# A change to a kernel

A Trainium2 kernel in raw Bass. Each change is traced through the code before it is run; then its result is given, and at the end why.

## The inputs

The reference program's inputs, by name, type and shape:

~~~text
L0_attn_x: float32 [16, 256, 128]
L0_attn_W_q: float32 [128, 1024]
L0_attn_W_k: float32 [128, 1024]
L0_attn_W_v: float32 [128, 1024]
L0_attn_W_o: float32 [1024, 128]
L0_ffn_router_w: float32 [128, 8]
L0_ffn_router_b: float32 [8]
L0_ffn_W1: float32 [8, 128, 64]
L0_ffn_b1: float32 [8, 64]
L0_ffn_W2: float32 [8, 64, 128]
L0_ffn_b2: float32 [8, 128]
L1_attn_W_qkv: float32 [128, 384]
L1_attn_b_qkv: float32 [384]
L1_attn_W_out: float32 [128, 128]
L1_attn_b_out: float32 [128]
L1_attn_rel_emb_k: float32 [129, 8]
L1_attn_rel_emb_v: float32 [129, 8]
L1_ffn_router_w: float32 [128, 8]
L1_ffn_w0_kernel: float32 [8, 128, 688]
L1_ffn_w1_kernel: float32 [8, 128, 688]
L1_ffn_wo_kernel: float32 [8, 688, 128]
~~~

## The kernel

This version passes the check below. Parts that the changes do not touch are left out, as marked.

~~~python
import concourse.bass as bass
from concourse import mybir
from contextlib import ExitStack
F32 = mybir.dt.float32
BF16 = mybir.dt.bfloat16
U32 = mybir.dt.uint32
I32 = mybir.dt.int32
ALU = mybir.AluOpType
ACT = mybir.ActivationFunctionType
AX = mybir.AxisListType
P = 128
B, T, D = 16, 256, 128
NT = B * T // P
TPG = 4
NG = NT // TPG
# ... lines 16 to 18 left out
PAIRS = H0 // 2
# ... lines 20 to 31 left out
    def sb(self, name, shape, dt=F32):
        return self.ctx.enter_context(self.nc.sbuf_tensor(name, shape, dt))
# ... lines 34 to 43 left out
def up(n):
    return max(n, 0) if isinstance(n, int) else n
# ... lines 46 to 49 left out
def constants(nc, ident, mask, iota_e, ltri, ones_bf, group_base, one, load, loaded):
    with Pool(nc) as m:
# ... lines 52 to 54 left out
        with nc.Block() as block:
# ... lines 56 to 60 left out
            def _(pool):
                nc.gpsimd.memset(ident[:, :], 0.0).then_inc(cs, 1)
                nc.gpsimd.memset(mask[:, :], 1.0).then_inc(cs, 1)
# ... lines 64 to 67 left out
                nc.gpsimd.iota(io_g[:, :], pattern=[[CAP, NG], [0, TPG]], base=TIE * ET, channel_multiplier=0).then_inc(cs, 1)
# ... lines 69 to 72 left out
                nc.gpsimd.affine_select(out=mask[:, 0:T], in_=mask[:, 0:T], compare_op=ALU.is_ge, fill=0.0,
                                        base=0, pattern=[[1, T]], channel_multiplier=-1).then_inc(cs, 1)
                nc.gpsimd.affine_select(out=mask[:, T:T + P], in_=mask[:, T:T + P], compare_op=ALU.is_ge, fill=0.0,
# ... lines 76 to 80 left out
def norm_stage(nc, x_all, xn_all, xnT_all, ident, router, logits, tag, loaded=None, loads=0):
    with Pool(nc) as m:
# ... lines 83 to 100 left out
        with nc.Block() as block:
            @block.vector
            def _(v):
# ... lines 104 to 115 left out
                done(nc.vector.tensor_tensor(rstd[:, :], mean[:, :], mean[:, :], ALU.mult))
                done(nc.vector.tensor_scalar(rstd[:, :], rstd[:, :], 0.25, EPS, ALU.mult, ALU.add))
                done(nc.vector.tensor_tensor(mean[:, :], stats[:, :, 2], stats[:, :, 5], ALU.add))
                done(nc.vector.tensor_scalar(mean[:, :], mean[:, :], 1.0 / D, None, ALU.mult))
                nc.vector.tensor_tensor(rstd[:, :], rstd[:, :], mean[:, :], ALU.add).then_inc(var_ready, 1)
                done(nc.vector.tensor_tensor(mean2[:, :], stats[:, :, 1], stats[:, :, 4], ALU.add))
                done(nc.vector.tensor_scalar(mean2[:, :], mean2[:, :], 0.5, None, ALU.mult))
                v.wait_ge(std_ready, 1)
                done(nc.vector.reciprocal(rstd[:, :], rstd[:, :]))
                def group(half):
                    g = half * 2
                    for i in range(2):
# ... lines 128 to 130 left out
                        for j in range(TPG):
                            t = (g + i) * TPG + j
                            ins = nc.vector.tensor_scalar(xn[i][:, j, :], x_all[:, bass.ds(t, 1), :],
                                                          mean2[:, bass.ds(t, 1)], rstd[:, bass.ds(t, 1)],
                                                          ALU.subtract, ALU.mult)
# ... lines 136 to 139 left out
                rolled(v, NG // 2, group)
                v.wait_ge(lg_kept, NG)
            @block.scalar
            def _(a):
                a.wait_ge(var_ready, 1)
                nc.scalar.activation(rstd[:, :], rstd[:, :], ACT.Sqrt).then_inc(std_ready, 1)
                def group(half):
                    g = half * 2
                    for i in range(2):
                        a.wait_ge(xT_done, g + i + 1)
                        a.wait_ge(xT_kept, g)
                        nc.scalar.activation(xT[i][:, :], ps_t[i][:, :], ACT.Copy).then_inc(xT_ready, 1)
                rolled(a, NG // 2, group)
                a.wait_ge(xT_ready, NG)
            @block.tensor
            def _(pe):
# ... lines 156 to 171 left out
                rolled(pe, NG // 2, group)
            @block.gpsimd
            def _(pool):
# ... lines 175 to 183 left out
                rolled(pool, NG // 2, group)
                pool.wait_ge(xT_kept, NG)
                if xn_all is not None:
                    pool.wait_ge(xn_kept, NG)
# ... lines 188 to 191 left out
def top2_steps(nc, v, done, soft, iota_e, m, tag, exp_start, exp_done):
# ... lines 193 to 199 left out
    done(nc.vector.tensor_tensor(soft[:, :, :], soft[:, :, :], bc(mx[:, :], 2, E), ALU.mult))
    picks = []
    rest = soft
    for k in range(2):
# ... lines 204 to 209 left out
        done(nc.vector.tensor_scalar(cand[:, :, :], hot[:, :, :], -16.0, None, ALU.mult))
# ... lines 211 to 215 left out
        if k == 0:
            rest = m.sb(tag + "rest", shape)
            done(nc.vector.tensor_tensor(cand[:, :, :], soft[:, :, :], hot[:, :, :], ALU.mult))
            done(nc.vector.tensor_tensor(rest[:, :, :], soft[:, :, :], cand[:, :, :], ALU.subtract))
    return picks
def ffn0_stage(nc, x_all, xnT_all, logits, router_b, W1, b1, W2, b2, ident, iota_e, attn_load, attn_loaded, load_tables):
    with Pool(nc) as m:
# ... lines 223 to 250 left out
        y_added = m.sem("f0y_added")
        with nc.Block() as block:
# ... lines 253 to 264 left out
            def _(v):
# ... lines 266 to 274 left out
                done(nc.vector.tensor_tensor(g1[:, :], g1[:, :], den[:, :], ALU.mult))
                done(nc.vector.tensor_tensor(g2[:, :], g2[:, :], den[:, :], ALU.mult))
                done(nc.vector.tensor_tensor(hot1[:, :, :], hot1[:, :, :], bc(g1[:, :], 2, E), ALU.mult))
                done(nc.vector.tensor_tensor(hot2[:, :, :], hot2[:, :, :], bc(g2[:, :], 2, E), ALU.mult))
                nc.vector.tensor_tensor(wt[:, :, :], hot1[:, :, :], hot2[:, :, :], ALU.add).then_inc(wt_ready, 1)
                def group(g):
                    for c in range(FC0):
                        v.wait_ge(h_ready, g * FC0 + c + 1)
                        v.wait_ge(w_done, g * FC0 + c + 1)
                        nc.vector.tensor_tensor(hw[:, c, :], h[:, c, :], ps_w[c % 2][:, :], ALU.mult).then_inc(hw_ready, 1)
                    v.wait_ge(y_done, g + 1)
                    xs = x_all[:, bass.ds(g * TPG, TPG), :]
                    nc.vector.tensor_tensor(xs, xs, ps_y[:, :, :], ALU.add).then_inc(y_added, 1)
                rolled(v, NG, group)
                v.wait_ge(y_added, NG)
            @block.scalar
            def _(a):
# ... lines 292 to 295 left out
                def group(g):
                    a.wait_ge(w_done, g * FC0)
                    nc.scalar.activation(wx[:, :, :, :], bc(wt[:, bass.ds(g * TPG, TPG), :], 3, FF0 // E), ACT.Copy).then_inc(wx_ready, 1)
                    a.wait_ge(wT_done, g + 1)
                    nc.scalar.activation(wT[:, :], ps_t[0:E, :], ACT.Copy).then_inc(wT_ready, 1)
# ... lines 301 to 304 left out
                rolled(a, NG, group)
            @block.tensor
            def _(pe):
# ... lines 308 to 313 left out
                def group(g, last=False):
# ... lines 315 to 319 left out
                        if c >= 2:
                            pe.wait_ge(hw_ready, up(g * FC0 + c - 1))
                        for j in range(TPG):
                            gates = wx[:, j, c * EPC:(c + 1) * EPC, :].rearrange("p e f -> p (e f)")
                            ins = nc.tensor.transpose(ps_w[c % 2][:, j * P:(j + 1) * P], gates, ident[:, :])
                        ins.then_inc(w_done, 1)
                    if not last:
                        hidden(g + 1)
                    pe.wait_ge(wT_ready, g + 1)
                    pe.wait_ge(hw_ready, (g + 1) * FC0)
                    pe.wait_ge(y_added, g)
                    for j in range(TPG):
                        for c in range(FC0):
                            nc.tensor.matmul(ps_y[:, j, :], hw[:, c, j * P:(j + 1) * P], w2[:, c, :],
                                             start=(c == 0), stop=False)
                        ins = nc.tensor.matmul(ps_y[:, j, :], wT[:, j * P:(j + 1) * P], b2s[:, :], start=False, stop=True)
                    ins.then_inc(y_done, 1)
                hidden(0)
                rolled(pe, NG - 1, group)
                group(NG - 1, last=True)
CAP = (int(2.0 * GT / E) + 3) // 4 * 4
HID = int(8.0 * D) * 2 // 3
HID = HID + (8 - HID) % 8
HC = -(-HID // P)
SLOTS = E * NG * CAP
ET = NG * CAP
DROPPED = float(2 * SLOTS)
BELOW = 104.0
TIE = 16
def attn0_stage(nc, a, x_all, xnT_all, xn_all, w_in, w_out, loaded, mask, one, zeros, ident, router, iota_e, ltri, ones_bf,
                group_base, gates, slot_ids, send_ids, sent, tin, front, bias_q, bias_k, bias_v, rel_st, tabs, pick, fold):
    HB = T + P
    LAST = B - 1
    NSTEPS, GSTEPS = 9, 13
    slots, skew, rv_dram = a["slots"], a["skew"], a["rv_table"]
# ... lines 355 to 363 stand in the diff
        xn = [m.sb(f"n1xn{i}", [P, 2, D]) for i in range(2)]
        xT = [m.sb(f"n1xT{i}", [P, T]) for i in range(2)]
        lg = m.sb("g1lg", [P, TPG, E])
        mx = m.sb("g1mx", [P, TPG])
        cand = [m.sb(f"g1cand{k}", [P, TPG, E]) for k in range(2)]
        rest = m.sb("g1rest", [P, TPG, E])
        idx = [m.sb(f"g1idx{k}", [P, TPG]) for k in range(2)]
        hot = [m.sb(f"g1hot{k}", [P, TPG, E], BF16) for k in range(2)]
        kept = [m.sb(f"g1kept{k}", [P, TPG, E], BF16) for k in range(2)]
        place = [m.sb(f"g1place{k}", [P, TPG, E]) for k in range(2)]
        pk = [m.sb(f"g1pk{k}", [P, TPG, E]) for k in range(2)]
        pos = [m.sb(f"g1pos{k}", [P, TPG]) for k in range(2)]
        slot = [m.sb(f"g1slot{k}", [P, TPG]) for k in range(2)]
        real = [m.sb(f"g1real{k}", [P, TPG]) for k in range(2)]
        gone = [m.sb(f"g1gone{k}", [P, TPG]) for k in range(2)]
        d_all = m.sb("g1d", [P, NT, E])
        m2_all = m.sb("g1m2", [P, NT])
        flat = m.sb("g1flat", [P, 2, NT])
        esum = m.sb("g1esum", [P, NT])
        rpad = m.sb("t1rpad", [HD, 2, BAND])
        rlow = m.sb("t1rlow", [HD, 2, BAND])
        rparts = [m.sb(f"t1parts{i}", [HD, 2, BAND], BF16) for i in range(PARTS)]
        rvd = m.sb("t1rvd", [1, TAB, HD])
        pool_taker = m.sb("a0pool_taker", [P, 2 * NG])
        taker = m.sb("a0taker", [1, 1])
        ps_qk = m.ps("a0ps_qk", (P, 2, T))
        ps_v = m.ps("a0ps_v", (P, 2, P))
        ps_A = [m.ps(f"a0ps_A{i}") for i in range(2)]
        ps_M = [m.ps(f"a0ps_M{i}") for i in range(2)]
        ps_o = m.ps("a0ps_o")
        ps_g = m.ps("a0ps_g", (P, 512))
        ps_y = ps_g[:, 0:2 * D].rearrange("p (j d) -> p j d", j=2)
        ps_t = ps_g[:, 0:T]
        ps_l = ps_g[:, T:T + 2 * E].rearrange("p (j e) -> p j e", j=2)
        ps_p = [ps_g[:, T + (k + 1) * TPG * E:T + (k + 2) * TPG * E].rearrange("p (q e) -> p q e", q=TPG) for k in range(2)]
# ... lines 399 to 401 left out
        v_done, v_ready = m.sem("a0v_done"), m.sem("a0v_ready")
        A_done, A_ready = m.sem("a0A_done"), m.sem("a0A_ready")
        M_done, M_ready = m.sem("a0M_done"), m.sem("a0M_ready")
        o_done, o_ready = m.sem("a0o_done"), m.sem("a0o_ready")
        y_done, y_added = m.sem("a0y_done"), m.sem("a0y_added")
# ... lines 407 to 410 left out
        gate_step = m.sem("g1step")
# ... lines 412 to 418 left out
        def groups(eng, batch):
            def pair(G):
                for bb in range(2):
                    batch(G * 2 + bb, bb, not isinstance(G, int) or G * 2 + bb > 0, G - 1, not isinstance(G, int) or G > 0)
            pair(0)
            pair(1)
            with eng.Fori(2, NG - 1) as G:
                pair(G)
            pair(NG - 1)
        with nc.Block() as block:
            @block.sync
            def _(sp):
# ... lines 431 to 449 left out
                sp.dma_start(xnT_all[:, B * T:(B + 2) * T], xnT_all[:, 0:2 * T]).then_inc(to, 16)
# ... lines 451 to 453 left out
            def _(pool):
                def copy_x(b):
                    if b > 1:
                        pool.wait_ge(v_done, (b - 1) * PAIRS)
                    nc.gpsimd.tensor_copy(xb[b % 2][:, :], xnT_all[:, b * T:(b + 1) * T]).then_inc(xb_ready, 1)
                def scatter_group(g, k):
                    pool.wait_ge(ids_ready[k], g + 1)
                    nc.gpsimd.tensor_tensor(pool_taker[:, 2 * g + k:2 * g + k + 1], one[:, :], one[:, :], ALU.mult)
# ... lines 462 to 466 left out
                    row = TAB - 1 if n == 0 else 0
                    if n == 1:
                        pool.wait_ge(listed, 16)
                    nc.gpsimd.tensor_tensor(rvd[:, :, :], tin.rv[:, :, :], tin.rv[:, row:row + 1, :].to_broadcast([1, TAB, HD]),
                                            ALU.subtract).then_inc(pool_made, 1)
                nc.gpsimd.memset(pick[:, :], 1.0).then_inc(pool_made, 1)
                pool.wait_ge(pool_made, 3)
                nc.gpsimd.affine_select(out=pick[:, :], in_=pick[:, :], compare_op=ALU.is_ge, fill=0.0,
                                        base=-(GI - 1) * HD, pattern=[[HD, GI]], channel_multiplier=1).then_inc(pool_made, 1)
                pool.wait_ge(pool_made, 4)
                nc.gpsimd.affine_select(out=pick[:, :], in_=pick[:, :], compare_op=ALU.is_ge, fill=0.0,
                                        base=GI * HD - 1, pattern=[[-HD, GI]], channel_multiplier=-1).then_inc(pool_made, 1)
                pool.wait_ge(zeroed, 16 * CLEARS)
                for b in range(1, B):
                    if b < LAST:
                        copy_x(b + 1)
                    if b % 2 == 0 and b >= 4:
                        scatter_group(b // 2 - 2, 1)
                    if b % 2 == 1 and b >= 3:
                        scatter_group(b // 2 - 1, 0)
                pool.wait_ge(pool_made, 5)
            @block.tensor
            def _(pe):
                def project_qk(b, p):
                    for i in range(2):
                        ins = nc.tensor.matmul(ps_qk[:, i, :], w_in[:, i, p * P:(p + 1) * P], xnT_all[:, bass.ds(b * T, T)],
                                               start=True, stop=True)
                    ins.then_inc(qk_done, 1)
                def scores(b, p):
                    pe.wait_ge(qk_ready, b * PAIRS + p + 1)
                    for h in range(2):
                        r = slice(h * DK, (h + 1) * DK)
                        nc.tensor.matmul(ps_A[h][:, 0:T], qk[r, 1, 0:P], qk[r, 0, :], start=True, stop=True)
                        nc.tensor.matmul(ps_A[h][:, T:HB], qk[r, 1, P:T], qk[r, 0, P:T],
# ... lines 501 to 506 stand in the diff
                    ins.then_inc(v_done, 1)
# ... lines 508 to 526 stand in the diff
                    if not isinstance(b, int) or b > 0:
                        pe.wait_ge(lg_kept, b)
                    for j in range(2):
                        for p in range(PAIRS):
                            ins = nc.tensor.matmul(ps_y[:, j, :], oT[:, p, j * P:(j + 1) * P], w_out[:, p, :],
                                                   start=(p == 0), stop=(p == PAIRS - 1))
                    ins.then_inc(y_done, 1)
                def transposes(b, bb):
                    pe.wait_ge(xn_ready, b + 1)
                    for j in range(2):
                        ins = nc.tensor.transpose(ps_t[:, j * P:(j + 1) * P], xn[bb][:, j, :], ident[:, :])
                    ins.then_inc(xT_done, 1)
                def route(b, bb):
                    pe.wait_ge(xnT_kept, b + 1)
                    for j in range(2):
                        ins = nc.tensor.matmul(ps_l[:, j, :], xT[bb][:, j * P:(j + 1) * P], router[:, :], start=True, stop=True)
                    ins.then_inc(lg_done, 1)
                def positions(g, k):
                    if k == 0:
                        pe.wait_ge(gate_step, g * GSTEPS + GSTEPS)
                    else:
                        pe.wait_ge(kept_ready[0], g + 1)
                    ins = nc.tensor.matmul(ps_p[k], ltri[:, :], hot[k][:, :, :], start=True, stop=False)
                    for r in range(1, TPG):
                        ins = nc.tensor.matmul(ps_p[k][:, r:TPG, :], ones_bf[:, :], hot[k][:, 0:TPG - r, :], start=False,
                                               stop=(k == 0 and r == TPG - 1))
                    if k == 1:
                        for r in range(TPG):
                            ins = nc.tensor.matmul(ps_p[k], ones_bf[:, :], kept[0][:, r:r + 1, :].to_broadcast([P, TPG, E]), start=False,
                                                   stop=(r == TPG - 1))
                    ins.then_inc(place_done[k], 1)
# ... lines 558 to 568 stand in the diff
                        if gating and bb == 1 and p == 5:
                            positions(g, 1)
                        if behind and p == 6:
                            if gating and bb == 1:
                                pe.wait_ge(placed[1], g + 1)
# ... lines 574 to 587 stand in the diff
                positions(NG - 1, 0)
                positions(NG - 1, 1)
            @block.scalar
            def _(act):
                nc.scalar.sem_inc(o_ready, 1)
# ... lines 593 to 601 stand in the diff
                        act.wait_ge(y_done, b)
                    nc.scalar.activation(oT[:, p, :], ps_o[:, 0:T], ACT.Copy).then_inc(o_ready, 1)
                def root(b):
                    act.wait_ge(var_ready, b + 1)
                    nc.scalar.activation(var[:, :], var[:, :], ACT.Sqrt).then_inc(std_ready, 1)
                def keep_xT(b, bb):
                    act.wait_ge(xT_done, b + 1)
                    nc.scalar.activation(xT[bb][:, :], ps_t, ACT.Copy)
                    nc.scalar.activation(xnT_all[:, bass.ds(b * T, T)], ps_t, ACT.Copy).then_inc(xnT_kept, 1)
                def batch(b, bb, behind, g, gating):
                    n = b * PAIRS
# ... lines 613 to 629 stand in the diff
                act.wait_ge(gate_step, NG * GSTEPS)
                nc.scalar.activation(d_all[:, :, :], d_all[:, :, :], ACT.Exp).then_inc(exp_done, 1)
                nc.scalar.activation(m2_all[:, :], m2_all[:, :], ACT.Exp).then_inc(exp_done, 1)
            @block.vector
            def _(v):
                def mask_A(n):
# ... lines 636 to 645 stand in the diff
                    nc.vector.tensor_tensor(xs, xs, ps_y, ALU.add).then_inc(y_added, 1)
                def moments(b):
                    s = b * NSTEPS
                    v.wait_ge(y_added, b + 1)
                    nc.vector.memset(taker[:, :], 0.0)
                    for j in range(2):
                        nc.vector.bn_stats(stats[:, j:j + 1, :], x_all[:, bass.ds(b * 2 + j, 1), :]).then_inc(norm_step, 1)
                    v.wait_ge(norm_step, s + 2)
                    nc.vector.tensor_tensor(dif[:, :], stats[:, :, 1], stats[:, :, 4], ALU.subtract).then_inc(norm_step, 1)
                    nc.vector.tensor_tensor(m2[:, :], stats[:, :, 2], stats[:, :, 5], ALU.add).then_inc(norm_step, 1)
                    nc.vector.tensor_tensor(tot[:, :], stats[:, :, 1], stats[:, :, 4], ALU.add).then_inc(norm_step, 1)
                    v.wait_ge(norm_step, s + 5)
                    nc.vector.scalar_tensor_tensor(out=var[:, :], in0=dif[:, :], scalar=0.25, in1=dif[:, :],
                                                   op0=ALU.mult, op1=ALU.mult).then_inc(norm_step, 1)
                    nc.vector.tensor_scalar(mean[:, :], tot[:, :], 0.5, None, ALU.mult).then_inc(norm_step, 1)
                    nc.vector.tensor_scalar(m2[:, :], m2[:, :], 1.0 / D, EPS, ALU.mult, ALU.add).then_inc(norm_step, 1)
                    v.wait_ge(norm_step, s + 8)
                    nc.vector.tensor_tensor(var[:, :], var[:, :], m2[:, :], ALU.add).then_inc(var_ready, 1)
                def normalise(b, bb):
                    s = b * NSTEPS
                    v.wait_ge(std_ready, b + 1)
                    nc.vector.reciprocal(rstd[:, :], var[:, :]).then_inc(norm_step, 1)
                    v.wait_ge(norm_step, s + 9)
                    for j in range(2):
                        ins = nc.vector.tensor_scalar(xn[bb][:, j, :], x_all[:, bass.ds(b * 2 + j, 1), :], mean[:, j:j + 1], rstd[:, j:j + 1],
                                                      ALU.subtract, ALU.mult)
                    ins.then_inc(xn_ready, 1)
                    for j in range(2):
                        nc.vector.tensor_scalar(xn_all[:, bass.ds(b * 2 + j, 1), :], x_all[:, bass.ds(b * 2 + j, 1), :], mean[:, j:j + 1],
                                                rstd[:, j:j + 1], ALU.subtract, ALU.mult)
                def keep_logits(b, bb):
                    v.wait_ge(lg_done, b + 1)
                    nc.vector.tensor_copy(lg[:, 2 * bb:2 * bb + 2, :], ps_l).then_inc(lg_kept, 1)
                def step(g, n, ins):
                    ins.then_inc(gate_step, 1)
                    v.wait_ge(gate_step, g * GSTEPS + n)
                def first_choice(g, part):
                    d = d_all[:, bass.ds(g * TPG, TPG), :]
                    if part == 0:
                        v.wait_ge(lg_kept, g * 2 + 2)
                        step(g, 1, nc.vector.reduce_max(mx[:, :], lg[:, :, :], AX.X))
                        step(g, 2, nc.vector.tensor_tensor(d, lg[:, :, :], bc(mx[:, :], 2, E), ALU.subtract))
                        step(g, 3, nc.vector.tensor_scalar(d, d, -BELOW, None, ALU.max))
                        step(g, 4, nc.vector.tensor_scalar(cand[0][:, :, :], d, 0.0, -float(TIE), ALU.is_equal, ALU.mult))
                        step(g, 5, nc.vector.tensor_tensor(cand[0][:, :, :], cand[0][:, :, :], bc(iota_e[:, :], 1, TPG), ALU.add))
                    else:
                        step(g, 6, nc.vector.tensor_reduce(idx[0][:, :], cand[0][:, :, :], AX.X, ALU.min))
                        step(g, 7, nc.vector.tensor_tensor(hot[0][:, :, :], cand[0][:, :, :], bc(idx[0][:, :], 2, E), ALU.is_equal))
                        step(g, 8, nc.vector.scalar_tensor_tensor(out=rest[:, :, :], in0=hot[0][:, :, :], scalar=-BELOW, in1=d,
                                                                  op0=ALU.mult, op1=ALU.add))
                def second_choice(g):
                    most = m2_all[:, bass.ds(g * TPG, TPG)]
                    step(g, 9, nc.vector.reduce_max(most, rest[:, :, :], AX.X))
                    step(g, 10, nc.vector.tensor_tensor(cand[1][:, :, :], rest[:, :, :], bc(most, 2, E), ALU.is_equal))
                    step(g, 11, nc.vector.scalar_tensor_tensor(out=cand[1][:, :, :], in0=cand[1][:, :, :], scalar=-float(TIE),
                                                               in1=bc(iota_e[:, :], 1, TPG), op0=ALU.mult, op1=ALU.add))
                    step(g, 12, nc.vector.tensor_reduce(idx[1][:, :], cand[1][:, :, :], AX.X, ALU.min))
                    step(g, 13, nc.vector.tensor_tensor(hot[1][:, :, :], cand[1][:, :, :], bc(idx[1][:, :], 2, E), ALU.is_equal))
                def keep_places(g, k):
# ... lines 705 to 707 left out
                    nc.vector.scalar_tensor_tensor(out=kept[k][:, :, :], in0=place[k][:, :, :], scalar=float(CAP), in1=hot[k][:, :, :],
                                                   op0=ALU.is_lt, op1=ALU.mult).then_inc(kept_ready[k], 1)
                def sums(g, k):
                    s = g * 7
                    v.wait_ge(kept_ready[k], g + 1)
                    nc.vector.tensor_tensor(pk[k][:, :, :], place[k][:, :, :], kept[k][:, :, :], ALU.mult).then_inc(id_step[k], 1)
# ... lines 714 to 716 left out
                def make_ids(g, k):
# ... lines 718 to 720 left out
                    nc.vector.scalar_tensor_tensor(out=slot[k][:, :], in0=idx[k][:, :], scalar=float(ET), in1=pos[k][:, :],
                                                   op0=ALU.mult, op1=ALU.add).then_inc(id_step[k], 1)
                    nc.vector.tensor_scalar(gone[k][:, :], flat[:, k, t], -DROPPED, DROPPED, ALU.mult, ALU.add).then_inc(id_step[k], 1)
# ... lines 724 to 726 left out
                    nc.vector.tensor_tensor(real[k][:, :], slot[k][:, :], flat[:, k, t], ALU.mult).then_inc(id_step[k], 1)
# ... lines 728 to 733 left out
                def tables(part):
                    rk, bq, bv, edge_v, e = tin.rk, tin.bq, tin.bv, tin.edge_v, NREL - 1
                    if part == 0:
                        v.wait_ge(tin.loaded, 16 * tin.LOADS)
                        nc.vector.tensor_scalar(bias_q[:, :], bq[:, 0:1], float(HD) ** -0.5, None, ALU.mult)
                        nc.vector.tensor_copy(bias_k[:, :], bq[:, 1:2])
                        tstep(1, nc.vector.tensor_scalar(rpad[:, 0, REL - 1:BAND], rk[:, :], rk[:, e:e + 1], None, ALU.subtract))
                        tstep(2, nc.vector.tensor_scalar(rpad[:, 1, 0:NREL], rk[:, :], rk[:, 0:1], None, ALU.subtract))
                    if part == 1:
                        tstep(3, nc.vector.tensor_copy(rpad[:, 0, 0:REL - 1], rpad[:, 0, REL - 1:REL].to_broadcast([HD, REL - 1])))
                        tstep(4, nc.vector.tensor_copy(rpad[:, 1, NREL:BAND], rpad[:, 1, NREL - 1:NREL].to_broadcast([HD, REL - 1])))
                        tstep(5, nc.vector.tensor_copy(rparts[0][:, :, :], rpad[:, :, :]))
                    if part == 2:
                        tstep(6, nc.vector.tensor_tensor(rlow[:, :, :], rpad[:, :, :], rparts[0][:, :, :], ALU.subtract))
                        tstep(7, nc.vector.tensor_copy(rparts[1][:, :, :], rlow[:, :, :]))
                    if part == 3:
                        tstep(8, nc.vector.tensor_tensor(rlow[:, :, :], rlow[:, :, :], rparts[1][:, :, :], ALU.subtract))
                        nc.vector.tensor_copy(rparts[2][:, :, :], rlow[:, :, :]).then_inc(made, 1)
                    if part == 4:
                        for n in range(2):
                            nc.vector.tensor_tensor(bias_v[:, n, :, :], bv[:, :].rearrange("p (h d) -> p h d", h=H1),
                                                    bc(edge_v[:, n, :], 1, H1), ALU.add)
                        tstep(9, nc.vector.memset(fold[:, :, :], 0.0))
                    if part == 5:
                        for q in range(QUAD):
                            ins = nc.vector.tensor_reduce(fold[:, q, q * HD:(q + 1) * HD],
                                                          ident[:, :].rearrange("p (r d) -> p d r", d=HD), AX.X, ALU.add)
                        ins.then_inc(made, 1)
                def batch(b, bb, behind, g, gating):
                    for p in range(PAIRS):
                        mask_A(b * PAIRS + p)
                        if not behind:
                            tables(p)
                        older = gating and (not isinstance(b, int) or b > 3)
                        if p == 0:
                            if behind and (not isinstance(b, int) or b > 1):
                                keep_logits(b - 2, bb)
                            if bb == 0 and older:
                                make_ids(g - 1, 1)
# ... lines 773 to 784 stand in the diff
                            if bb == 1 and gating:
                                keep_places(g, 0)
                            if behind:
                                normalise(b - 1, 1 - bb)
                        if p == 5 and bb == 1 and gating:
                            sums(g, 0)
                            keep_places(g, 1)
                        if p == 6 and bb == 1 and gating:
# ... lines 793 to 799 stand in the diff
                keep_logits(LAST - 1, 0)
                make_ids(g - 1, 1)
                add_y(LAST)
                moments(LAST)
                normalise(LAST, LAST % 2)
                keep_logits(LAST, 1)
                first_choice(g, 0)
                first_choice(g, 1)
                second_choice(g)
                keep_places(g, 0)
                sums(g, 0)
                keep_places(g, 1)
                make_ids(g, 0)
                sums(g, 1)
                make_ids(g, 1)
                v.wait_ge(exp_done, 2)
                nc.vector.reduce_sum(esum[:, :], d_all[:, :, :], AX.X).then_inc(gate_end, 1)
                v.wait_ge(gate_end, 1)
                nc.vector.reciprocal(esum[:, :], esum[:, :]).then_inc(gate_end, 1)
                v.wait_ge(gate_end, 2)
                nc.vector.tensor_tensor(gates[:, 0, :], esum[:, :], flat[:, 0, :], ALU.mult).then_inc(gate_end, 1)
                nc.vector.tensor_tensor(m2_all[:, :], m2_all[:, :], esum[:, :], ALU.mult).then_inc(gate_end, 1)
                v.wait_ge(gate_end, 4)
                nc.vector.tensor_tensor(gates[:, 1, :], m2_all[:, :], flat[:, 1, :], ALU.mult)
def hrows(c):
    return min(P, HID - c * P)
ZW = 16
ZP = SLOTS // P * ZW // (2 * (P - 1))
CLEARS = D // ZW + 2 * 8 // ZP
def clear_dram(sp, zeros, slots_dram, skew, zeroed):
    for z in range(D // ZW):
        sp.dma_start(slots_dram.rearrange("(p s) d -> p s d", p=P)[:, :, z * ZW:(z + 1) * ZW],
                     zeros[:, :, :]).then_inc(zeroed, 16)
    some = zeros[:, :, :].rearrange("p a b -> p (a b)")[:, 0:ZP * 2 * (P - 1)].rearrange("p (n c) -> p n c", n=ZP)
    for p in range(0, HP, ZP):
        sp.dma_start(skew[0][:, p:p + ZP, 2 * BAND:2 * PITCH], some).then_inc(zeroed, 16)
        sp.dma_start(skew[1][:, p:p + ZP, 0:2 * (P - 1)], some).then_inc(zeroed, 16)
def ffn1_stage(nc, w0_d, w1_d, wo_d, slots_dram, eo_dram, xn_all, send_ids, sent, ident, x_all, b_out, xnT_all, front, parts, one, bias_q, bias_k):
    GH = NG // 2
    N = GH * CAP
    PAIRS1 = 2 * E // 2
    with Pool(nc) as m:
# ... lines 842 to 852 left out
        ps_o = [m.ps(f"f1ps_o{i}", (P, GH, D)) for i in range(2)]
# ... lines 854 to 864 left out
        with nc.Block() as block:
            @block.sync
            def _(sp):
                def experts(half, r):
# ... lines 869 to 877 left out
                    if half == 0 and isinstance(r, int):
# ... lines 879 to 904 left out
            def _(pe):
# ... lines 906 to 911 left out
                def step(R, i, last=False):
# ... lines 913 to 924 left out
                    if isinstance(R, int) and q == 1:
                        pe.wait_ge(front.sm["qk_ready"], 2)
                    for s in range(GH):
                        for c in range(HC):
                            n = hrows(c)
                            ins = nc.tensor.matmul(ps_o[i][:, s, :], hid[0:n, c, s * P:(s + 1) * P], wo[i][0:n, c, :],
# ... lines 931 to 936 left out
                for n in range(2):
                    multiply_qk(nc, front, ps_o[n][:, :, :].rearrange("p (w j) d -> p w (j d)", w=2), xnT_all, n)
# ... lines 939 to 943 left out
            def _(a):
                def keep_T(R, i):
                    a.wait_ge(xT_done, R * 2 + i + 1)
                    nc.scalar.activation(xT[i][:, :], ps_t[i][:, :], ACT.Copy).then_inc(xT_ready, 1)
                def step(R, i, last=False):
# ... lines 949 to 958 left out
                    nc.scalar.activation(eo[i][:, :, :], ps_o[i][:, :, :], ACT.Copy).then_inc(o_ready, 1)
                def pair(R):
                    for i in range(2):
                        step(R, i)
                        if isinstance(R, int) and i == 0:
                            keep_qk(nc, a, front, ps_o[1][:, :, :].rearrange("p (w j) d -> p w (j d)", w=2), bias_q, bias_k, 1)
                keep_qk(nc, a, front, ps_o[0][:, :, :].rearrange("p (w j) d -> p w (j d)", w=2), bias_q, bias_k, 0)
# ... lines 966 to 970 left out
            def _(v):
                def pair(R):
                    for i in range(2):
                        q = R * 2 + i
                        for u in range(HC):
# ... lines 976 to 978 left out
                            nc.vector.tensor_tensor(hid[0:n, u, :], ge[0:n, u % 2, :], ps_b[u % 2][0:n, :], ALU.mult).then_inc(hid_ready, 1)
# ... lines 980 to 1001 left out
class Attn1Front:
    def __init__(self, m):
# ... lines 1004 to 1009 left out
        names = ("loaded xb_ready qk_done qk_ready split parts_out stacked0 stacked1 v_done v_ready R_done R_ready "
                 "S_done S_ready P_ready T_done Ta_ready Tv_ready X_done X_ready c_done cT_ready rrep_ready "
                 "rdT_done rdT_ready y_done y_added pool_step vec_step cleared ids_ready rows_in first_added combined").split()
# ... lines 1013 to 1018 left out
        ins = nc.tensor.matmul(ps_p[:, w, :], front.w_in[:, w, :], xnT_all[:, bass.ds(n * T, T)], start=True, stop=True)
# ... lines 1020 to 1026 left out
def split_qk(ops, eng, front, one, n, free, count):
# ... lines 1028 to 1031 left out
    for k in range(PARTS):
        ins = ops.tensor_tensor(prt[:, k, :, :], src[:, :, :], bc(one[:, :].to_broadcast([P, T]), 1, 2), ALU.mult)
# ... lines 1034 to 1081 left out
def attn1_stage(nc, front, x_all, xnT_all, a, gates, slot_ids, ident, one, bias_q, bias_k, bias_v, rel_st, tabs, pick, fold):
    skew, parts = a["skew"], a["parts"]
    S2 = 2 * B
    LAG = 2
    RING = 4
    with Pool(nc) as m:
# ... lines 1088 to 1118 left out
        def steps(eng, step):
            for i in range(4):
                step(0, i)
            with eng.Fori(1, B // 2) as r:
# ... lines 1123 to 1132 left out
        def tiles_behind(r, i):
            return 2 if not isinstance(r, int) else i
        with nc.Block() as block:
            @block.tensor
            def _(pe):
                def project_qk(n):
                    pe.wait_ge(sm["v_ready"], up(n - 1))
# ... lines 1140 to 1170 left out
                def rel_values(s, b, it, k):
                    pe.wait_ge(sm["X_ready"], up(s * 4 + k - 1))
                    if k == 1:
                        pe.wait_ge(sm["v_ready"], b + 1)
# ... lines 1175 to 1185 left out
                def weigh(s, b, it, q):
                    if q == 0:
                        pe.wait_ge(sm["rdT_ready"], s + 1)
                        pe.wait_ge(sm["v_ready"], b + 1)
# ... lines 1190 to 1201 left out
                def reciprocals(s):
                    pe.wait_ge(sm["rrep_ready"], s + 1)
                    pe.wait_ge(sm["y_added"], s)
# ... lines 1205 to 1208 left out
                def step(r, i):
# ... lines 1210 to 1213 left out
                    behind = tiles_behind(r, i)
                    prev_b = r * 2 + par - (1 if it == 0 else 0)
                    for hp in range(HP):
# ... lines 1217 to 1222 left out
                        elif behind >= 1:
# ... lines 1224 to 1226 left out
                        if behind >= 2 and hp == 1:
                            project_out(s - 2)
                        if behind >= 1:
# ... lines 1230 to 1248 left out
                for k in range(4):
                    rel_values(last, B - 1, 1, k)
                for q in range(QUAD):
                    weigh(last, B - 1, 1, q)
# ... lines 1253 to 1255 left out
            def _(act):
                def keep_R(s, hp):
# ... lines 1258 to 1260 left out
                    nc.scalar.activation(Rt[:, hp, :, :], ps_R[:, :, :].rearrange("p n c -> p c n"), ACT.Copy).then_inc(sm["R_ready"], 1)
# ... lines 1262 to 1266 left out
                def keep_rdT(s):
                    act.wait_ge(sm["rdT_done"], s + 1)
                    act.wait_ge(sm["cT_ready"], s)
                    nc.scalar.activation(rdT[:, :], rdT_ps, ACT.Copy).then_inc(sm["rdT_ready"], 1)
                def keep_T(s, it, k):
                    act.wait_ge(sm["T_done"], s * HP + k + 1)
                    act.wait_ge(sm["c_done"], up(s - 1))
                    nc.scalar.activation(PT[it][:, :, 2 * k:2 * k + 2, :].rearrange("p j h i -> p h j i"), ps_T[k % 2][:, :, :, :],
                                         ACT.Copy).then_inc(sm["Ta_ready"], 1)
                def step(r, i):
                    s = r * 4 + i
                    it, par = tile_of(i)
                    behind = tiles_behind(r, i)
                    for hp in range(HP):
                        keep_R(s + 1, hp)
                        exponentials(s, it, hp)
                        if hp % 2 == 0:
                            if hp >= LAG:
                                keep_T(s, it, hp - LAG)
                            elif behind >= 1:
                                keep_T(s - 1, 1 - it, hp + HP - LAG)
                        if behind >= 1 and hp == 2:
# ... lines 1289 to 1297 left out
            def _(v):
                def keep_v(n):
                    v.wait_ge(sm["v_done"], n + 1)
                    v.wait_ge(sm["c_done"], n * 2)
                    for tile in range(2):
                        to = vx[:, tile, :, :, :].rearrange("p j (g q) c -> p j g q c", q=QUAD)
                        src = ps_p[:, 0, :].rearrange("p (j g q d) -> p j g q d", j=2, q=QUAD, d=HD)
                        bias = bias_v[:, tile, :, :].rearrange("p (g q) d -> p g q d", q=QUAD)
                        for q in range(QUAD):
                            ins = nc.vector.tensor_tensor(to[:, :, :, q, q * HD:(q + 1) * HD], src[:, :, :, q, :],
                                                          bc(bias[:, :, q, :], 1, 2), ALU.add)
                    ins.then_inc(sm["v_ready"], 1)
# ... lines 1310 to 1322 left out
                def pick_diagonal(s, k):
# ... lines 1324 to 1326 left out
                    nc.vector.tensor_tensor(out, ps_X[k % 2], bc(bc(pick[:, :], 1, H1), 1, 2), ALU.mult).then_inc(sm["X_ready"], 1)
                def divide(s):
# ... lines 1329 to 1331 left out
                    nc.vector.tensor_tensor(cT[:, :], ctx_ps, rdT[:, :], ALU.mult).then_inc(sm["cT_ready"], 1)
                def add_y(s):
                    v.wait_ge(sm["y_done"], s + 1)
                    xs = x_all[:, bass.ds(s, 1), :]
                    nc.vector.tensor_tensor(xs, xs, y_ps.unsqueeze(1), ALU.add).then_inc(sm["y_added"], 1)
                def combine(s):
                    v.wait_ge(sm["rows_in"], (s + 1) * 32)
                    v.wait_ge(sm["y_added"], s + 1)
                    xs = x_all[:, bass.ds(s, 1), :]
                    for k in range(2):
                        if k == 1:
                            v.wait_ge(sm["first_added"], s + 1)
                        nc.vector.scalar_tensor_tensor(out=xs, in0=rows[:, k:k + 1, :], scalar=gates[:, k, bass.ds(s, 1)], in1=xs,
                                                       op0=ALU.mult, op1=ALU.add).then_inc(sm["first_added" if k == 0 else "combined"], 1)
# ... lines 1346 to 1356 left out
                def step(r, i):
                    s = r * 4 + i
                    it, par = tile_of(i)
                    behind = tiles_behind(r, i)
                    for hp in range(HP):
                        add_scores(r, i, hp)
                        if hp == 0:
                            if behind >= 2:
                                divide(s - 2)
                            if it == 1:
                                keep_v(r * 2 + par)
                        if hp == 1 and behind >= 1:
                            invert(s - 1, 1 - it)
                        if hp % 2 == 1:
                            if hp >= LAG:
                                keep_T(s, it, hp - LAG)
                            elif behind >= 1:
                                keep_T(s - 1, 1 - it, hp + HP - LAG)
                        if hp == 1 and behind >= 2:
                            add_y(s - 2)
                        if behind >= 1 and 3 <= hp < 7:
                            pick_diagonal(s - 1, hp - 3)
                        if hp == 7 and behind >= 2:
# ... lines 1380 to 1395 left out
                v.wait_ge(sm["combined"], 2 * B)
            @block.gpsimd
            def _(pool):
# ... lines 1399 to 1401 left out
                def gather(s):
# ... lines 1403 to 1405 left out
                    nc.gpsimd.tensor_tensor(pool_taker[:, :], one[:, :], one[:, :], ALU.mult)
# ... lines 1407 to 1425 left out
            def _(sp):
# ... lines 1427 to 1466 left out
                sp.wait_ge(stacked[0], (B // 2 + 1) * STACK)
                sp.wait_ge(sm["parts_out"], (B + 2) * 16)
                for q in range(QUARTERS - 1):
                    sp.wait_ge(skew_in[q], (2 * B + 1) * 16)
                sp.wait_ge(skew_out[3], (2 * B + 1) * 16)
# ... lines 1472 to 1479 left out
def program(nc, a):
    with Pool(nc) as m:
# ... lines 1482 to 1489 left out
        xnT_all = m.sb("xnT_all", [P, (B + 2) * T])
# ... lines 1491 to 1500 left out
        with Pool(nc) as t:
# ... lines 1502 to 1508 left out
            with Pool(nc) as g:
                mask = g.sb("mask", [P, T + P])
# ... lines 1511 to 1515 left out
                w_out0 = g.sb("a0w_out", [P, PAIRS, D])
                w_loaded = g.sem("a0loaded")
                constants(nc, ident, mask, iota_e, ltri, ones_bf, group_base, one, load, x_loaded)
# ... lines 1519 to 1524 left out
                attn0_stage(nc, a, x_all, xnT_all, xn_all, w_in0, w_out0, w_loaded, mask, one, zeros, ident, router[:, 1, :], iota_e, ltri,
# ... lines 1526 to 1535 left out
def kernel(**inputs):
# ... lines 1537 to 1550 left out
    aps["out"] = nc.dram_tensor("out", (B, T, D), F32, kind="ExternalOutput").ap()
# ... lines 1552 to 1554 left out
~~~

## The check

Each version is built for the chip and then run in the instruction-level simulator with its race detector on. The run must end, and the outputs must be finite and agree with the reference within bounds. A version can fail by a data race, a semaphore race, a deadlock, NaN or inf, wrong values, a read of memory that it has not written, or a refusal by the build. The simulator fills memory that was never written with NaN and refuses most reads of bytes that still belong to an earlier tile.

## Change 1, to the kernel above

~~~diff
--- before.py
+++ after.py
@@ -355,9 +355,9 @@
     with Pool(nc) as m:
         xb = [m.sb(f"a0xb{i}", [P, T]) for i in range(2)]
         qk = m.sb("a0qk", [P, 2, T])
-        vv = m.sb("a0v", [P, 2, P])
+        vv = [m.sb(f"a0v{i}", [P, 2, P]) for i in range(2)]
         AT = [m.sb(f"a0AT{i}", [P, HB]) for i in range(2)]
-        MT = [m.sb(f"a0MT{i}", [P, HB]) for i in range(2)]
+        MT = [[m.sb(f"a0MT{i}{h}", [P, HB]) for h in range(2)] for i in range(2)]
         oT = m.sb("a0oT", [P, PAIRS, T])
         stats = m.sb("n1stats", [P, 2, 6])
         dif, m2, tot, var, mean, rstd = [m.sb("n1" + n, [P, 2]) for n in "dif m2 tot var mean rstd".split()]
@@ -501,6 +501,8 @@
                                          start=True, stop=True).then_inc(A_done, 1)
                 def values(b, p, bb):
                     pe.wait_ge(xb_ready, b + 1)
+                    if p > 0 or not isinstance(b, int) or b > 0:
+                        pe.wait_ge(v_ready, b * PAIRS + p)
                     for j in range(2):
                         ins = nc.tensor.matmul(ps_v[:, j, :], xb[bb][:, j * P:(j + 1) * P], w_in[:, 2, p * P:(p + 1) * P],
                                                start=True, stop=True)
@@ -508,19 +510,21 @@
                 def squares(b, p):
                     for h in range(2):
                         pe.wait_ge(A_ready, (b * PAIRS + p) * 2 + h + 1)
+                        if p > 0 or not isinstance(b, int) or b > 0:
+                            pe.wait_ge(M_ready, (b * PAIRS + p - 1) * 2 + h + 1)
                         nc.tensor.matmul(ps_M[h][:, 0:T], AT[h][:, 0:P], AT[h][:, 0:T], start=True, stop=True)
                         nc.tensor.matmul(ps_M[h][:, T:HB], AT[h][:, P:T], AT[h][:, P:T], start=True, stop=False)
                         nc.tensor.matmul(ps_M[h][:, T:HB], AT[h][:, T:HB], AT[h][:, T:HB],
                                          start=False, stop=True).then_inc(M_done, 1)
-                def outputs(n):
+                def outputs(n, i):
                     pe.wait_ge(o_ready, n + 1)
                     pe.wait_ge(v_ready, n + 1)
                     rows = [slice(h * DK, (h + 1) * DK) for h in range(2)]
                     for h, r in enumerate(rows):
                         pe.wait_ge(M_ready, n * 2 + h + 1)
-                        nc.tensor.matmul(ps_o[r, 0:T], vv[:, 0, r], MT[h][:, 0:T], start=True, stop=False)
+                        nc.tensor.matmul(ps_o[r, 0:T], vv[i][:, 0, r], MT[i][h][:, 0:T], start=True, stop=False)
                     for h, r in enumerate(rows):
-                        ins = nc.tensor.matmul(ps_o[r, P:T], vv[:, 1, r], MT[h][:, T:HB], start=False, stop=True)
+                        ins = nc.tensor.matmul(ps_o[r, P:T], vv[i][:, 1, r], MT[i][h][:, T:HB], start=False, stop=True)
                     ins.then_inc(o_done, 1)
                 def project_out(b):
                     pe.wait_ge(o_ready, (b + 1) * PAIRS + 1)
@@ -558,11 +562,13 @@
                 def batch(b, bb, behind, g, gating):
                     for p in range(PAIRS):
                         scores(b, p)
+                        if behind or p > 1:
+                            outputs(b * PAIRS + p - 2, p % 2)
                         if p < PAIRS - 1:
                             project_qk(b, p + 1)
                         elif not isinstance(b, int) or b < LAST:
                             project_qk(b + 1, 0)
-                        if behind and p == 1:
+                        if behind and p == 2:
                             project_out(b - 1)
                         if gating and bb == 1 and p == 3:
                             positions(g, 0)
@@ -574,14 +580,13 @@
                             transposes(b - 1, 1 - bb)
                         if behind and p == 7:
                             route(b - 1, 1 - bb)
-                        if behind or p > 0:
-                            outputs(b * PAIRS + p - 1)
                         values(b, p, bb)
                         squares(b, p)
                 pe.wait_ge(loaded, 16 * 4)
                 project_qk(0, 0)
                 groups(pe, batch)
-                outputs(B * PAIRS - 1)
+                outputs(B * PAIRS - 2, 0)
+                outputs(B * PAIRS - 1, 1)
                 project_out(LAST)
                 transposes(LAST, LAST % 2)
                 route(LAST, LAST % 2)
@@ -593,9 +598,9 @@
                 def keep_qk(n):
                     act.wait_ge(qk_done, n + 1)
                     nc.scalar.activation(qk[:, :, :], ps_qk[:, :, :], ACT.Copy).then_inc(qk_ready, 1)
-                def keep_v(n):
+                def keep_v(n, i):
                     act.wait_ge(v_done, n + 1)
-                    nc.scalar.activation(vv[:, :, :], ps_v[:, :, :], ACT.Copy).then_inc(v_ready, 1)
+                    nc.scalar.activation(vv[i][:, :, :], ps_v[:, :, :], ACT.Copy).then_inc(v_ready, 1)
                 def keep_o(n, p, b):
                     act.wait_ge(o_done, n + 1)
                     if p == 0 and (not isinstance(b, int) or b > 0):
@@ -613,17 +618,18 @@
                     for p in range(PAIRS):
                         if behind and p == 4:
                             root(b - 1)
+                        if p > 1:
+                            keep_o(n + p - 2, p - 2, b)
+                        elif behind:
+                            keep_o(n + p - 2, PAIRS + p - 2, b - 1)
                         if p < PAIRS - 1 or not isinstance(b, int) or b < LAST:
                             keep_qk(n + p + 1)
                         if behind and p == 6:
                             keep_xT(b - 1, 1 - bb)
-                        if p > 0:
-                            keep_o(n + p - 1, p - 1, b)
-                        elif behind:
-                            keep_o(n - 1, PAIRS - 1, b - 1)
-                        keep_v(n + p)
+                        keep_v(n + p, p % 2)
                 keep_qk(0)
                 groups(act, batch)
+                keep_o(B * PAIRS - 2, PAIRS - 2, LAST)
                 keep_o(B * PAIRS - 1, PAIRS - 1, LAST)
                 root(LAST)
                 keep_xT(LAST, LAST % 2)
@@ -636,10 +642,10 @@
                     for h in range(2):
                         v.wait_ge(A_done, n * 2 + h + 1)
                         nc.vector.tensor_tensor(AT[h][:, :], ps_A[h][:, 0:HB], mask[:, :], ALU.mult).then_inc(A_ready, 1)
-                def mask_M(n):
+                def mask_M(n, i):
                     for h in range(2):
                         v.wait_ge(M_done, n * 2 + h + 1)
-                        nc.vector.tensor_tensor(MT[h][:, :], ps_M[h][:, 0:HB], mask[:, :], ALU.mult).then_inc(M_ready, 1)
+                        nc.vector.tensor_tensor(MT[i][h][:, :], ps_M[h][:, 0:HB], mask[:, :], ALU.mult).then_inc(M_ready, 1)
                 def add_y(b):
                     v.wait_ge(y_done, b + 1)
                     xs = x_all[:, bass.ds(b * 2, 2), :]
@@ -773,12 +779,13 @@
                             if bb == 1 and gating:
                                 first_choice(g, 0)
                         if p == 1:
+                            if bb == 1 and gating:
+                                first_choice(g, 1)
+                        if p == 2:
+                            if bb == 1 and gating:
+                                second_choice(g)
                             if behind:
                                 add_y(b - 1)
-                            if bb == 1 and gating:
-                                first_choice(g, 1)
-                        if p == 2 and bb == 1 and gating:
-                            second_choice(g)
                         if p == 3 and behind:
                             moments(b - 1)
                         if p == 4:
@@ -793,7 +800,7 @@
                             make_ids(g, 0)
                         if p == 7 and bb == 1 and gating:
                             sums(g, 1)
-                        mask_M(b * PAIRS + p)
+                        mask_M(b * PAIRS + p, p % 2)
                 nc.vector.memset(zeros[:, :, :], 0.0).then_inc(zero_ready, 1)
                 groups(v, batch)
                 g = NG - 1
~~~

### Trace

1. The diff, hunk by hunk.
 - Hunk 1: `vv` becomes two tiles and `MT` becomes 2x2 tiles.
 - Hunk 2: `values` gains a wait on `v_ready`.
 - Hunk 3: `squares` gains a wait on `M_ready`; `outputs(n, i)` reads `vv[i]` and `MT[i][h]`.
 - Hunk 4: PE `batch` issues `outputs` for pair p-2 right after `scores`; `project_out(b - 1)` moves from p 1 to p 2.
 - Hunk 5: the old `outputs` call goes; the PE tail gets two `outputs`.
 - Hunk 6: `keep_v` takes an index.
 - Hunk 7: ACT's `keep_o` lags by two and moves before `keep_qk`; the tail gains one.
 - Hunk 8: `mask_M` takes an index.
 - Hunk 9: Vector moves `add_y(b - 1)` from p 1 to p 2, and places it after `second_choice(g)`.
 - Hunk 10: the `mask_M` call passes p % 2.

2. Space and names. `vv` adds 2*128*4 = 1024 bytes per partition, and `MT` adds two tiles of HB = 384 fp32, 2*1536 = 3072 bytes. The total cannot be formed from the printed lines and the growth is small. No bare `vv[:` or `MT[h]` use remains in the printed lines. Operand kinds are unchanged: matmul from SBUF, Vector with one PSUM input.

3. Parity. `i` is p % 2 in the loop, while the tail uses 0 for pair B*PAIRS-2 and 1 for B*PAIRS-1. `tables(p)` runs to part 5 and p reaches 7; PAIRS taken as 8 keeps n % 2 equal to p % 2 across batches. At b = 1, p = 0: `outputs(6, 0)` reads what batch 0, p = 6 wrote with index 0. Consistent.

4. `vv[i]`: could `keep_v(n, i)` overwrite it while `outputs(n-2, i)` still reads? In ACT's slot for n, `keep_o(n-2)` comes first and waits `o_done` n-1, raised by the last matmul of `outputs(n-2)`. At b = 0, p = 0 and 1 there is no earlier reader. Ordered. The read side has `pe.wait_ge(v_ready, n + 1)` with its own n.

5. `ps_v`: the old guard for `values(n)` was `outputs(n-1)` waiting `v_ready` n. The new line `pe.wait_ge(v_ready, b * PAIRS + p)` asks for n, which is `keep_v(0..n-1)` done. At n = 0 it is skipped, and nothing has been read yet.

6. `ps_M[h]` and `MT`. `squares(n)` waits `M_ready` 2(n-1)+h+1. For n = 5, h = 0 that is 9: eight from pairs 0 to 3, plus pair 4's h = 0. Right count. `mask_M(n)` rewrites `MT[i][h]`, last read by `outputs(n-2)`; it waits `M_done` 2n+h+1, raised in `squares(n)`, which follows `outputs(n-2)` on PE. The Trainium skill's TensorE page says matmuls complete in program order, so this holds. `AT` is covered in the same way: `scores(n+1)` follows `squares(n)`.

7. `ps_o` and `oT`. `outputs(m)` waits `o_ready` m+1: one from `sem_inc` plus m `keep_o`, so pair m-1 has been evacuated. `project_out(b-1)` at p = 2 waits `o_ready` 8b+1, which is `keep_o(8b-1)`, done in ACT's slot p = 1. `keep_o(8b, 0, b)` in slot 2 waits `y_done` b before rewriting `oT`. PE issues `outputs(8b)` and then `project_out(b-1)` in slot 2, neither needing that `keep_o`. No cycle.

8. Deadlock elsewhere. PE slot n needs `keep_qk(n)`, `keep_v(n-1)`, `mask_M(n-1)` and `mask_A(n)`. The first three sit in slot n-1 and the last opens Vector's slot n. Vector's slot 2 `add_y` needs `y_done` from PE slot 2, issued before that slot's `squares`. ACT's slot 6 `keep_xT` needs `transposes`, which precede `values(6)`, and the new `v_ready` wait there asks only for `keep_v(5)`. Everything advances.

9. The bank `ps_g`. It is one [P, 512] fp32 tile, 2048 bytes, one bank: `ps_y` and `ps_t` are columns 0:256, `ps_l` starts at 256, and `ps_p[k]` comes after. The Trainium skill's PSUM page says TensorE writing and VectorE reading one bank and quadrant at once collide even on disjoint columns. So every Vector read of `ps_y` must be ordered against every PE write of `ps_p`.

10. Which line orders `add_y(b-1)` before `positions(g, 0)`? `positions` with k = 0 waits only `pe.wait_ge(gate_step, g * GSTEPS + GSTEPS)`, met by step 13, the last of `second_choice`. Before the change, Vector ran `add_y` at p = 1 and `second_choice` at p = 2, so on its FIFO queue step 13 came after the `ps_y` read. Now at p = 2 the order is `second_choice(g)`, then `add_y(b - 1)`. Step 13 is raised before `add_y` even starts, so this wait no longer covers it.

11. Does another PE wait cover it? Take b = 3, G = 1, g = 0, bb = 1, gating true. After `project_out(2)` in slot 2, PE runs `values(3,2)` (`v_ready` 26) and `squares(3,2)`: `A_ready` 53 and 54 from `mask_A(26)`, at the head of Vector slot 2, and `M_ready` 51 and 52 from `mask_M(25)` in slot 1. In slot 3, `scores` waits `qk_ready` 28, from ACT slot 2 after `keep_o(24)`, which needs `y_done` 3 but not `y_added`. `outputs(25, 1)` waits `o_ready` 26, `v_ready` 26 and `M_ready` 51 and 52. Then `project_qk`, then `positions(0, 0)` with `gate_step` 13. None needs `add_y(2)` finished. `mask_M(26)`, the first thing after `add_y` that PE awaits, is only asked for in `squares(3,3)`, after `positions`.

12. Can ACT carry the order? Its first dependency on `add_y` is `root` at p = 4 through `var_ready`; slot 4 is later than `positions` at p = 3. `y_added` is waited on by `moments` alone in the printed lines of this stage, on Vector. The PE body between `scores` and `positions` is fully printed. So PE may write `ps_p[0]`, 128 partitions of bank `ps_g`, while Vector reads `ps_y` from the same bank. Both are released at about the same moment: step 13 frees PE, and Vector's next instruction is `add_y`.

13. The remaining `ps_g` users. `transposes` at p = 6 wait `placed[1]` and `xn_ready`; `project_out` waits `lg_kept`, and at p = 2 `keep_logits` from p = 0 precedes it. In the tail `add_y(LAST)` comes before `first_choice`, so `positions(NG-1, 0)` is ordered there. Only the loop's odd batches with gating are exposed, from b = 3 on.

14. Weighing. The double buffering of `vv` and `MT` holds with its new waits, and no deadlock appears. The fault is the swapped order in hunk 9: nothing orders the `add_y` read of `ps_y` against the `positions(g, 0)` write in the same bank. The columns are disjoint, so values need not differ in the simulator; the forecast is a PSUM bank conflict reported as a race, first possible at b = 3. The doubt left is whether the check sees it through ordering or through actual overlap in time, and the release pattern makes overlap likely too.

Verdict before the run: it fails with a data race (chance of passing: 15 in 100).

### Result

The version failed with a data race.

~~~text
PsumBankConflict: PSUM bank conflict (core 0): PE WRITE(a0ps_g) and the earlier DVE READ(a0ps_g) both use PSUM bank 7, partitions 0-31, and nothing orders them: the earlier instruction is DVE instruction #323 and engine PE is only synchronized with DVE instructions through #322.
Prior Instruction I-4367 : DVE TensorTensor wait:S[a0y_done]>=3 out=[dt.float32@x_all_set+512:[[4096, 128], [1, 256]]] in=[dt.float32@x_all_set+512:[[4096, 128], [1, 256]], dt.float32@a0ps_g_set:[[512, 128], [1, 256]]] op=AluOpType.add  update:S[a0y_added]++1
Current Instruction I-2081 :  PE Matmult wait:S[g1step]>=13 out=[dt.float32@a0ps_g_set+288:[[512, 128], [1, 32]]] in=[dt.bfloat16@g1hot0_set:[[32, 128], [1, 32]], dt.bfloat16@ltri_set:[[128, 128], [1, 128]]] start_tensor_calc=True stop_tensor_calc=False tile_size=(128, 128) tile_position=(0, 0) 
~~~

## Trying a fix

Steps 10 and 11 found it: DVE #323 is `add_y(2)` with `a0y_done` 3, PE's write waits `g1step` 13, and 13 is raised by #322, ahead of the `ps_y` read. Putting `add_y` first in slot 2 keeps its new place and restores the order.

~~~diff
--- before.py
+++ after.py
@@ -783,8 +783,8 @@
                                 first_choice(g, 1)
                         if p == 2:
+                            if behind:
+                                add_y(b - 1)
                             if bb == 1 and gating:
                                 second_choice(g)
-                            if behind:
-                                add_y(b - 1)
                         if p == 3 and behind:
                             moments(b - 1)
~~~

Step 13 now follows `add_y` on Vector, so the existing `gate_step` wait covers the bank read. The new risk is a cycle: Vector waits `y_done` before `second_choice`. `project_out` in PE slot 2 needs only the slot 0 `mask_M` and `keep_logits` and earlier `keep_o` work, and `positions` comes in slot 3, so none appears. Counts and space are unchanged. A second bank conflict hidden behind the first remains the smaller doubt. Chance of passing: 91 in 100.

The patched version passed the check.

The pass bears out the order and shows no cycle in the simulator; the patched version was not run on a chip. The patch cures the fault by undoing only the swap; `add_y` stays at p = 2, but `second_choice` can no longer run before it. The forecast's "needs only the slot 0 `mask_M`" is false: to reach `project_out`, PE also passes `squares` of slot 1, which waits for that slot's `mask_A`. That creates no cycle.

## Why change 1 failed

The deciding rule is in the Trainium skill's PSUM page: two engines on one bank and quadrant collide even at disjoint columns. In the passing kernel `add_y(b - 1)` stood at p = 1, ahead of `second_choice(g)` on Vector's in-order queue, so step 13 covered its read. By that page, where the two overlap in time on a chip the run ends with an error status and the colliding read mostly gets wrong data (not run here).

The trace in hindsight. Step 10 decided it: "Step 13 is raised before `add_y` even starts". Step 11 then ruled out PE's other waits, with numbers that recount: `v_ready` 26, `A_ready` 53 and 54, `M_ready` 51 and 52, `qk_ready` 28. The result settles step 14's doubt: the checker objected because nothing orders the pair, naming the synchronised instruction and not an overlap in time. The failing pair is at b = 3, as step 13 named. Step 3 took PAIRS as 8: `PAIRS = H0 // 2` is printed, but the line that sets `H0` is left out. The pass of the patched version, which keeps the rotated `vv` and `MT`, agrees with steps 4 to 8 in the simulator, though no run tested those hunks alone.

To carry over. When a block is moved later on an engine's queue, check every semaphore raised by the instructions it moved past: a wait elsewhere may have covered the moved block only through queue order. Include PSUM views that share a bank at disjoint columns.
